# A change to a kernel

A Trainium2 kernel in Tile for eight cores. Each change is traced through the code before it is run; then its result is given, and at the end why.

## The inputs

From the reference program:

~~~python
kernel_name = 'mk_vit_tower_d1_tok_img768_r4_a660a4'
~~~

The reference program's inputs, by name, type and shape, before any split over the cores:

~~~text
x: bfloat16 [64, 3, 96, 96]
L0_tok_W: bfloat16 [768, 192]
L0_attn_W_attn: bfloat16 [576, 192]
L0_attn_b_attn: bfloat16 [576]
L0_attn_W_o: bfloat16 [192, 192]
L0_attn_b_o: bfloat16 [192]
L0_ffn_router_w: bfloat16 [8, 192]
L0_ffn_w1: bfloat16 [8, 192, 768]
L0_ffn_b1: bfloat16 [8, 768]
L0_ffn_w2: bfloat16 [8, 768, 192]
L0_ffn_b2: bfloat16 [8, 192]
~~~

## The kernel

This version passes the check below. Lines that stand in the diff are not repeated here, as marked.

~~~python
# ... lines 1 to 12 stand in the diff
    return {"x": (("core_a", "core_b", "hbm"), None, None, None)}
# ... lines 14 to 20 stand in the diff
            c[32 * j + r, 128 + 64 + r] = 1
            c[32 * j + r, 384:420] = mask[r]
        for r in range(4):
            c[32 * j + r, 256 + 32 + r] = 1
            c[32 * j + r, 256 + 96 + r] = 1
            c[32 * j + r, 420:456] = mask[32 + r]
    return c.astype(ml_dtypes.bfloat16)
def kernel(tc, ins, outs):
    nc = tc.nc
    V, S, G, T, Y = nc.vector, nc.scalar, nc.gpsimd, nc.tensor, nc.sync
    x, Wt = ins["x"], ins["L0_tok_W"]
    Wa, ba, Wo, bo = ins["L0_attn_W_attn"], ins["L0_attn_b_attn"], ins["L0_attn_W_o"], ins["L0_attn_b_o"]
    rw, w1, b1, w2, b2 = (ins["L0_ffn_" + k] for k in ("router_w", "w1", "b1", "w2", "b2"))
    out = outs[0]
# ... lines 35 to 315 stand in the diff
~~~

## The check

Each version is built for the chip and then run in the instruction-level simulator with its race detector on. The run must end, and the outputs must be finite and agree with the reference within bounds. A version can fail by a data race, a semaphore race, a deadlock, NaN or inf, wrong values, a read of memory that it has not written, or a refusal by the build. The simulator fills memory that was never written with NaN and refuses most reads of bytes that still belong to an earlier tile. Tile gives a tile its slot at its first write; tiles of one tag take their slots in the order in which the code first writes them, while other ready work may be reordered; a deadlock over slots is found when the kernel is built.

## Change 1, to the kernel above

~~~diff
--- before.py
+++ after.py
@@ -1,12 +1,13 @@
 import numpy as np
 import ml_dtypes
 from concourse import mybir, bass
+from concourse.replica_groups import get_cc_xor_peer_info
 BF = mybir.dt.bfloat16
 F32 = mybir.dt.float32
 AF = mybir.ActivationFunctionType
 ALU = mybir.AluOpType
 AX = mybir.AxisListType
-NT = 288
+NH = 144
 NEG = -30000.0
 EPS = 1e-5
 def input_shard_spec():
@@ -14,7 +15,8 @@
 def _consts():
     c = np.zeros((128, 456), np.float32)
     c[:, 0:128] = np.eye(128)
-    mask = np.triu(np.full((36, 36), NEG, np.float32), 1)
+    pos = np.arange(36)
+    mask = np.where(pos[None, :] > pos[:, None], NEG, 0.0)
     for j in range(4):
         for r in range(32):
             c[32 * j + r, 128 + r] = 1
@@ -35,281 +37,356 @@
     cdram = nc.inline_tensor(_consts())
     with (
         tc.sbuf_pool(name="sb", bufs=1) as sb,
-        tc.sbuf_pool(name="hp", bufs=2) as hp,
-        tc.psum_pool(name="ps", bufs=6) as ps,
+        tc.sbuf_pool(name="hp", bufs=3) as hp,
+        tc.psum_pool(name="ps", bufs=2) as ps,
+        tc.psum_pool(name="pd", bufs=2) as pd,
         tc.psum_pool(name="pacc", bufs=1) as pacc,
     ):
         def bank(name, dt=F32):
             return ps.tile([128, 512 if dt == F32 else 1024], dt, name=name, tag="bank")
-        xs = sb.tile([128, 4, 6, 96], BF, name="xs")
-        wt = sb.tile([128, 16, 192], BF, name="wt")
+        def dbank(name, dt=F32):
+            return pd.tile([128, 2, 512 if dt == F32 else 1024], dt, name=name, tag="dbank")
+        xs = sb.tile([72, 2, 16, 6, 16], BF, name="xs")
+        xg = sb.tile([72, 2, 2, 6, 8, 16], BF, name="xg")
+        wt = sb.tile([128, 2, 3, 192], BF, name="wt")
         cst = sb.tile([128, 456], BF, name="cst")
         wa = sb.tile([96, 6, 192], BF, name="wa")
         wo = sb.tile([96, 2, 192], BF, name="wo")
         rwt = sb.tile([8, 192], BF, name="rwt")
-        V.memset(xs[:], 0.0)
-        V.memset(wt[:], 0.0)
+        xd = x.rearrange("(hf b) c (gy py) w -> hf (b c gy) (py w)", hf=2, py=16)
         for hf in range(2):
-            for c in range(3):
-                eng = (Y, S)[hf]
-                for b in range(4):
-                    eng.dma_start(
-                        out=xs[64 * hf + 16 * c:64 * hf + 16 * c + 16, b],
-                        in_=x[4 * hf + b, c].rearrange("(gy py) w -> py gy w", py=16))
-        for hf in range(2):
-            for c in range(3):
-                Y.dma_start(
-                    out=wt[64 * hf + 16 * c:64 * hf + 16 * c + 16],
-                    in_=Wt.rearrange("(py px c) e -> c py px e", py=16, px=16)[c])
+            Y.dma_start(out=xs[:, hf].rearrange("p a b c -> p (a b c)"), in_=xd[hf])
         S.dma_start(out=cst[:], in_=cdram[:, :])
-        S.dma_start(out=wa[:], in_=Wa.rearrange("(k p) i -> p k i", p=96))
-        S.dma_start(out=wo[:], in_=Wo.rearrange("(k p) i -> p k i", p=96))
-        S.dma_start(out=rwt[:], in_=rw[:, :])
-        ident = cst[:, 0:128]
-        WAT = sb.tile([97, 2, 3, 12, 32], BF, name="WAT")
+        S.dma_start(out=wt[:].rearrange("p h c e -> p h (c e)"),
+                    in_=Wt.rearrange("(h p c) e -> p h (c e)", h=2, c=3))
+        G.dma_start(out=wa[:], in_=Wa.rearrange("(k p) i -> p k i", p=96))
+        WAT = sb.tile([97, 2, 2, 12, 32], BF, name="WAT")
         WVT = sb.tile([97, 2, 192], BF, name="WVT")
         WOT = sb.tile([97, 2, 192], BF, name="WOT")
         RT = sb.tile([96, 2, 8], BF, name="RT")
         V.memset(WAT[:], 0.0)
-        Y.dma_start(out=WAT[96:97, 1, 0:2, :, 0:16],
+        G.dma_start(out=WAT[96:97, 1, :, :, 0:16],
                     in_=ba[0:384].rearrange("(o t h d) -> o t h d", o=1, t=2, h=12))
-        Y.dma_start(out=WVT[96:97, 1, :], in_=ba[384:576].rearrange("(o d) -> o d", o=1))
-        Y.dma_start(out=WOT[96:97, 1, :], in_=bo.rearrange("(o d) -> o d", o=1))
-        w1s = sb.tile([97, 2, 8, 768], BF, name="w1s")
+        G.dma_start(out=WVT[96:97, 1, :], in_=ba[384:576].rearrange("(o d) -> o d", o=1))
+        G.dma_start(out=wo[:], in_=Wo.rearrange("(k p) i -> p k i", p=96))
+        G.dma_start(out=WOT[96:97, 1, :], in_=bo.rearrange("(o d) -> o d", o=1))
+        G.dma_start(out=rwt[:], in_=rw[:, :])
+        w1s = sb.tile([97, 2, 8, 128, 6], BF, name="w1s")
         w2s = sb.tile([128, 8, 6, 192], BF, name="w2s")
         b2s = sb.tile([8, 192], BF, name="b2s")
-        G.dma_start(out=w1s[96:97, 1], in_=b1.rearrange("(o e) f -> o e f", o=1))
         G.dma_start(out=b2s[:], in_=b2[:, :])
+        G.dma_start(out=w1s[96:97, 1].rearrange("o e p k -> o e (p k)"), in_=b1.rearrange("(o e) f -> o e f", o=1))
         for e in range(8):
-            G.dma_start(out=w1s[0:96, :, e, :], in_=w1[e].rearrange("(k p) f -> p k f", p=96))
-            G.dma_start(out=w2s[:, e], in_=w2[e].rearrange("(k p) c -> p k c", p=128))
-        for k in range(2):
-            pt = bank("pwa", BF)
-            for r in range(6):
-                T.transpose(pt[0:96, r * 96:(r + 1) * 96], wa[:, r, k * 96:(k + 1) * 96], ident[0:96, 0:96])
-            S.copy(WAT[0:96, k, 0:2, :, 0:16], pt[0:96, 0:384].rearrange("p (t h d) -> p t h d", t=2, h=12))
-            S.copy(WVT[0:96, k, :], pt[0:96, 384:576])
-            pt = bank("pwo", BF)
-            for r in range(2):
-                T.transpose(pt[0:96, r * 96:(r + 1) * 96], wo[:, r, k * 96:(k + 1) * 96], ident[0:96, 0:96])
-            T.transpose(pt[0:96, 192:200], rwt[:, k * 96:(k + 1) * 96], ident[0:8, 0:8])
-            S.copy(WOT[0:96, k, :], pt[0:96, 0:192])
-            S.copy(RT[:, k, :], pt[0:96, 192:200])
-        h = sb.tile([72, 4, 192], F32, name="h")
-        hn = sb.tile([72, 4, 192], BF, name="hn")
-        hnT = sb.tile([97, 2, 288], BF, name="hnT")
-        V.memset(hnT[96:97, :, :], 1.0)
-        epsT = sb.tile([128, 1], F32, name="epsT")
-        V.memset(epsT[:], EPS)
-        def layernorm(src, dst, stats, mv, rstd):
-            for g in range(4):
-                V.bn_stats(out=stats[:, g, :], in_=src(g))
-                V.bn_aggr(out=mv[:, g, :], in_=stats[:, g, :])
-            S.activation(rstd[:], mv[:, :, 1], AF.Ln, bias=epsT[0:72, :])
-            S.activation(rstd[:], rstd[:], AF.Exp, scale=-0.5)
-            for g in range(4):
-                V.tensor_scalar(dst[:, g, :], src(g), mv[:, g, 0:1], rstd[:, g:g + 1], ALU.subtract, ALU.mult)
-        def to_T(src, dst):
-            for g in range(4):
-                pt = bank("ptr", BF)
+            Y.dma_start(out=w1s[0:96, :, e].rearrange("p k a b -> p k (a b)"),
+                        in_=w1[e].rearrange("(k p) f -> p k f", p=96))
+            Y.dma_start(out=w2s[:, e], in_=w2[e].rearrange("(p k) c -> p k c", k=6))
+        ident = cst[:, 0:128]
+        nhalf = sb.tile([128, 8], F32, name="nhalf")
+        G.memset(nhalf[:], -0.5)
+        P = sb.tile([128, 4, 12, 64], BF, name="P")
+        G.memset(P[:].bitcast(F32), 0.0)
+        S.preload_act_table(AF.Exp)
+        def weights_T():
+            for k in range(2):
+                pt = bank("pwa", BF)
+                for r in range(6):
+                    T.transpose(pt[0:96, r * 96:(r + 1) * 96], wa[:, r, k * 96:(k + 1) * 96], ident[0:96, 0:96])
+                S.copy(WAT[0:96, k, :, :, 0:16], pt[0:96, 0:384].rearrange("p (t h d) -> p t h d", t=2, h=12))
+                V.tensor_copy(WVT[0:96, k, :], pt[0:96, 384:576])
+        def weights_T2():
+            for k in range(2):
+                pt = bank("pwo", BF)
+                for r in range(2):
+                    T.transpose(pt[0:96, r * 96:(r + 1) * 96], wo[:, r, k * 96:(k + 1) * 96], ident[0:96, 0:96])
+                T.transpose(pt[0:96, 192:200], rwt[:, k * 96:(k + 1) * 96], ident[0:8, 0:8])
+                S.copy(WOT[0:96, k, :], pt[0:96, 0:192])
+                S.copy(RT[:, k, :], pt[0:96, 192:200])
+        H = [dict() for _ in range(2)]
+        for hf in range(2):
+            d = H[hf]
+            d["h"] = sb.tile([72, 2, 192], F32, name=f"h{hf}")
+            d["hnT"] = sb.tile([97, 2, NH + 32], BF, name=f"hnT{hf}")
+            d["yT"] = sb.tile([97, 2, NH], BF, name=f"yT{hf}")
+            d["hn2T"] = sb.tile([97, 2, NH], BF, name=f"hn2T{hf}")
+            d["Vs"] = sb.tile([128, 2, 12, 17], BF, name=f"Vs{hf}")
+            d["QT"] = sb.tile([128, 3 * NH + 32], BF, name=f"QT{hf}")
+            d["KT"] = sb.tile([128, 3 * NH], BF, name=f"KT{hf}")
+            d["h2"] = sb.tile([72, 2, 192], F32, name=f"h2{hf}")
+            d["h2T"] = sb.tile([96, 2, NH], BF, name=f"h2T{hf}")
+            d["xT"] = sb.tile([128, 2, 3, 4, 6, 6], BF, name=f"xT{hf}")
+            G.memset(d["hnT"][:], 0.0)
+            G.memset(d["hnT"][96:97], 1.0)
+            G.memset(d["yT"][96:97], 1.0)
+            G.memset(d["hn2T"][96:97], 1.0)
+            G.memset(d["Vs"][:], 1.0)
+            G.memset(d["QT"][:, 3 * NH:], 0.0)
+        def rstd_of(mv, name):
+            r = sb.tile([72, 2], F32, name=name)
+            G.tensor_scalar(r[:], mv[:, :, 1], EPS, None, ALU.add)
+            G.tensor_tensor(r[:], r[:], nhalf[0:72, 0:2], ALU.pow)
+            return r
+        def to_T(src, dst, name):
+            pt = bank(name, BF)
+            for k in range(2):
+                for g in range(2):
+                    T.transpose(pt[0:96, (2 * k + g) * 72:(2 * k + g + 1) * 72],
+                                src[:, g, k * 96:(k + 1) * 96], ident[0:72, 0:72])
+            S.copy(dst[0:96, :, 0:NH], pt[0:96, 0:2 * NH].rearrange("p (k t) -> p k t", k=2))
+        def embed_T(hf):
+            d = H[hf]
+            for ph in range(2):
+                (V.tensor_copy if ph == 0 else S.copy)(
+                    xg[:, hf, ph], xs[:, hf, 8 * ph:8 * ph + 8].rearrange("p a g b -> p g a b"))
+                pt = bank("pxt", BF)
+                for gx in range(6):
+                    T.transpose(pt[:, gx * 72:(gx + 1) * 72], xg[:, hf, ph, gx].rearrange("p a b -> p (a b)"), ident[0:72, 0:72])
+                for c in range(3):
+                    src = pt[:, 0:432].rearrange("p (gx b c gy) -> p c b gy gx", gx=6, b=4, c=3)[:, c]
+                    (V.tensor_copy if c != 1 else S.copy)(d["xT"][:, ph, c], src)
+        def embed(hf):
+            d = H[hf]
+            hn = sb.tile([72, 2, 192], BF, name=f"hn{hf}")
+            st = sb.tile([72, 2, 6], F32, name=f"st{hf}")
+            mv = sb.tile([72, 2, 2], F32, name=f"mv{hf}")
+            pe = bank("pe")
+            for g in range(2):
+                n = 0
+                for ph in range(2):
+                    for c in range(3):
+                        T.matmul(pe[0:72, g * 192:(g + 1) * 192],
+                                 lhsT=d["xT"][:, ph, c, 2 * g:2 * g + 2].rearrange("p b x y -> p (b x y)"),
+                                 rhs=wt[:, ph, c, :], start=(n == 0), stop=(n == 5))
+                        n += 1
+                S.copy(d["h"][:, g, :], pe[0:72, g * 192:(g + 1) * 192])
+                V.bn_stats(out=st[:, g, :], in_=pe[0:72, g * 192:(g + 1) * 192])
+                V.bn_aggr(out=mv[:, g, :], in_=st[:, g, :])
+            rs = rstd_of(mv, f"rs{hf}")
+            for g in range(2):
+                V.tensor_scalar(hn[:, g, :], d["h"][:, g, :], mv[:, g, 0:1], rs[:, g:g + 1], ALU.subtract, ALU.mult)
+            to_T(hn, d["hnT"], "phn")
+        def qkv(hf):
+            d = H[hf]
+            hnT = d["hnT"]
+            for t in range(2):
+                pq = bank("pq")
+                for c in range(3):
+                    for k in range(2):
+                        kk = 96 + k
+                        T.matmul(pq[:, c * NH:(c + 1) * NH],
+                                 lhsT=WAT[0:kk, k, t, 4 * c:4 * c + 4, :].rearrange("p h d -> p (h d)"),
+                                 rhs=hnT[0:kk, k, 0:NH], start=(k == 0), stop=(k == 1))
+                if t == 0:
+                    S.mul(d["QT"][:, 0:3 * NH], pq[:, 0:3 * NH], 0.25)
+                else:
+                    V.tensor_copy(d["KT"][:], pq[:, 0:3 * NH])
+            pv = bank("pv")
+            for p in range(2):
+                for i in range(2):
+                    img = 2 * p + i
+                    for k in range(2):
+                        kk = 96 + k
+                        T.matmul(pv[64 * p:64 * p + 64, i * 192:(i + 1) * 192],
+                                 lhsT=hnT[0:kk, k, img * 36:img * 36 + 64], rhs=WVT[0:kk, k, :],
+                                 start=(k == 0), stop=(k == 1))
+            V.tensor_copy(d["Vs"][:, :, :, 0:16], pv[:, 0:384].rearrange("p (i h d) -> p i h d", i=2, h=12))
+        def attn(hf):
+            d = H[hf]
+            QT, KT = d["QT"], d["KT"]
+            PT = sb.tile([128, 4, 3, 128], BF, name=f"PT{hf}")
+            Pv = P[:, :, 6 * hf:6 * hf + 6, :]
+            sbk = [dbank("psS"), dbank("psS")]
+            for m in range(2):
+                for j in range(4):
+                    r0 = 32 * j
+                    T.matmul(sbk[j // 2][:, j % 2, 0:216].rearrange("p (n k) -> p n k", k=36),
+                             lhsT=cst[r0:r0 + 32, 128 + 128 * m:256 + 128 * m],
+                             rhs=cst[r0:r0 + 32, 384 + 36 * m:420 + 36 * m].unsqueeze(1).to_broadcast([32, 6, 36]),
+                             start=(m == 0), stop=False, tile_position=(r0, 0), skip_group_check=True)
+            for jp in range(2):
+                for hh in range(3):
+                    for p in range(2):
+                        n = 2 * hh + p
+                        for i in range(2):
+                            img = 2 * p + i
+                            o = hh * NH + img * 36
+                            for jj in range(2):
+                                r0 = 32 * (2 * jp + jj)
+                                T.matmul(sbk[jp][64 * i:64 * i + 64, jj, n * 36:(n + 1) * 36],
+                                         lhsT=QT[r0:r0 + 32, o:o + 64], rhs=KT[r0:r0 + 32, o:o + 36],
+                                         start=False, stop=True, tile_position=(r0, 64 * i), skip_group_check=True)
+            for jp in range(2):
+                mx = sb.tile([128, 2, 6], F32, name=f"mx{hf}{jp}")
+                Dd = sb.tile([128, 2, 6, 36], F32, name=f"Dd{hf}{jp}")
+                sv = sbk[jp][:, :, 0:216].rearrange("p j (n k) -> p j n k", k=36)
+                V.tensor_reduce(mx[:], sv, AX.X, ALU.max)
+                V.tensor_tensor(Dd[:], sv, mx[:].unsqueeze(3).to_broadcast([128, 2, 6, 36]), ALU.subtract)
+                S.activation(Pv[:, 2 * jp:2 * jp + 2, :, 0:36], Dd[:], AF.Exp)
+                pt = bank("ppt", BF)
+                for jj in range(2):
+                    j = 2 * jp + jj
+                    for hh in range(3):
+                        T.transpose(pt[:, (3 * jj + hh) * 128:(3 * jj + hh + 1) * 128],
+                                    Pv[:, j, 2 * hh:2 * hh + 2, :].rearrange("p n k -> p (n k)"), ident[:])
+                S.copy(PT[:, 2 * jp:2 * jp + 2].rearrange("p j h q -> p (j h q)"), pt[:, 0:768])
+            y = sb.tile([128, 2, 192], BF, name=f"y{hf}")
+            pys = dbank("py")
+            for hd in range(12):
+                hh, j = hd // 4, hd % 4
+                for i in range(2):
+                    for p in range(2):
+                        T.matmul(pys[64 * i:64 * i + 64, p, hd * 17:(hd + 1) * 17],
+                                 lhsT=PT[64 * p:64 * p + 36, j, hh, 64 * i:64 * i + 64],
+                                 rhs=d["Vs"][64 * p:64 * p + 36, i, hd, :], start=True, stop=True)
+            rc = sb.tile([128, 2, 12], F32, name=f"rc{hf}")
+            yv = pys[:, :, 0:204].rearrange("p a (h d) -> p a h d", h=12)
+            V.reciprocal(rc[:], yv[:, :, :, 16])
+            V.tensor_tensor(y[:].rearrange("p a (h d) -> p a h d", h=12), yv[:, :, :, 0:16],
+                            rc[:].unsqueeze(3).to_broadcast([128, 2, 12, 16]), ALU.mult)
+            pt = bank("pyt", BF)
+            for p in range(2):
                 for k in range(2):
-                    T.transpose(pt[0:96, k * 72:(k + 1) * 72], src[:, g, k * 96:(k + 1) * 96], ident[0:72, 0:72])
-                S.copy(dst[0:96, :, g * 72:(g + 1) * 72], pt[0:96, 0:144].rearrange("p (k t) -> p k t", k=2))
-        for g in range(4):
-            p0 = 64 * (g // 2)
-            pe = bank("pe")
-            for px in range(16):
-                xv = xs[p0:p0 + 48, 2 * (g % 2):2 * (g % 2) + 2].rearrange(
-                    "p b gy (gx px) -> p (b gy gx) px", px=16)
-                T.matmul(pe[0:72, 0:192], lhsT=xv[:, :, px], rhs=wt[p0:p0 + 48, px, :],
-                         start=(px == 0), stop=(px == 15))
-            S.copy(h[:, g, :], pe[0:72, 0:192])
-        st1 = sb.tile([72, 4, 6], F32, name="st1")
-        mv1 = sb.tile([72, 4, 2], F32, name="mv1")
-        rs1 = sb.tile([72, 4], F32, name="rs1")
-        layernorm(lambda g: h[:, g, :], hn, st1, mv1, rs1)
-        to_T(hn, hnT)
-        QT = sb.tile([128, 3, 288], BF, name="QT")
-        KT = sb.tile([128, 3, 288], BF, name="KT")
-        for t, dst in ((0, QT), (1, KT)):
-            for c in range(3):
-                pq = bank("pq")
+                    T.transpose(pt[0:96, (2 * p + k) * 128:(2 * p + k + 1) * 128],
+                                y[:, p, k * 96:(k + 1) * 96], ident[:])
+            for p in range(2):
+                S.copy(d["yT"][0:96, :, p * 72:(p + 1) * 72].rearrange("p k (i q) -> p k i q", i=2),
+                       pt[0:96, p * 256:(p + 1) * 256].rearrange("p (k i q) -> p k i q", k=2, i=2)[:, :, :, 0:36])
+        def post(hf):
+            d = H[hf]
+            hn2 = sb.tile([72, 2, 192], BF, name=f"hn2{hf}")
+            h2b = sb.tile([72, 2, 192], BF, name=f"h2b{hf}")
+            st = sb.tile([72, 2, 6], F32, name=f"st2{hf}")
+            mv = sb.tile([72, 2, 2], F32, name=f"mv2{hf}")
+            h2 = d["h2"]
+            for p in range(2):
+                po = bank("po")
                 for k in range(2):
                     kk = 96 + k
-                    T.matmul(pq[:, 0:288], lhsT=WAT[0:kk, k, t, 4 * c:4 * c + 4, :].rearrange("p h d -> p (h d)"),
-                             rhs=hnT[0:kk, k, :], start=(k == 0), stop=(k == 1))
-                if t == 0:
-                    S.mul(dst[:, c, :], pq[:, 0:288], 0.25)
-                else:
-                    V.tensor_copy(dst[:, c, :], pq[:, 0:288])
-        Vs = sb.tile([100, 4, 12, 17], BF, name="Vs")
-        V.memset(Vs[:], 1.0)
-        for hb in range(2):
-            pv = bank("pv")
-            for b in range(2):
-                for i in range(2):
-                    img = 2 * (2 * hb + b) + i
+                    T.matmul(po[0:72, 0:192], lhsT=d["yT"][0:kk, k, p * 72:(p + 1) * 72], rhs=WOT[0:kk, k, :],
+                             start=(k == 0), stop=(k == 1))
+                V.tensor_tensor(h2[:, p, :], po[0:72, 0:192], d["h"][:, p, :], ALU.add)
+                V.bn_stats(out=st[:, p, :], in_=h2[:, p, :])
+                V.bn_aggr(out=mv[:, p, :], in_=st[:, p, :])
+            rs = rstd_of(mv, f"rs2{hf}")
+            for p in range(2):
+                V.tensor_scalar(hn2[:, p, :], h2[:, p, :], mv[:, p, 0:1], rs[:, p:p + 1], ALU.subtract, ALU.mult)
+            to_T(hn2, d["hn2T"], "phn2")
+            G.tensor_copy(h2b[:], h2[:])
+            to_T(h2b, d["h2T"], "ph2")
+        io = sb.tile([72, 8], F32, name="io")
+        G.iota(io[:], pattern=[[1, 8]], base=0, channel_multiplier=0, allow_small_or_imprecise_dtypes=True)
+        def router(hf):
+            d = H[hf]
+            n = lambda s: f"{s}{hf}"
+            lg = sb.tile([72, 2, 8], F32, name=n("lg"))
+            pl = bank("pl")
+            for g in range(2):
+                for k in range(2):
+                    T.matmul(pl[0:72, g * 8:(g + 1) * 8], lhsT=d["hn2T"][0:96, k, g * 72:(g + 1) * 72],
+                             rhs=RT[:, k, :], start=(k == 0), stop=(k == 1))
+            V.tensor_copy(lg[:], pl[0:72, 0:16].rearrange("p (g e) -> p g e", g=2))
+            m8 = sb.tile([72, 2, 8], F32, name=n("m8"))
+            i8 = sb.tile([72, 2, 8], mybir.dt.uint32, name=n("i8"))
+            i8f = sb.tile([72, 2, 8], F32, name=n("i8f"))
+            for g in range(2):
+                V.max(out=m8[:, g, :], in_=lg[:, g, :])
+                V.max_index(out=i8[:, g, :], in_max=m8[:, g, :], in_values=lg[:, g, :])
+            V.tensor_copy(i8f[:], i8[:])
+            th = sb.tile([72, 2], F32, name=n("th"))
+            g1 = sb.tile([72, 2, 2], F32, name=n("g1"))
+            V.tensor_tensor(th[:], m8[:, :, 0], m8[:, :, 1], ALU.subtract)
+            S.activation(th[:], th[:], AF.Tanh, scale=0.5)
+            V.tensor_scalar(g1[:, 0, :], th[:], 0.5, 0.5, ALU.mult, ALU.add)
+            V.tensor_scalar(g1[:, 1, :], th[:], -0.5, 0.5, ALU.mult, ALU.add)
+            gates = sb.tile([72, 2, 2, 8], F32, name=n("gates"))
+            gb = sb.tile([72, 2, 8], BF, name=n("gb"))
+            for r in range(2):
+                V.tensor_tensor(gates[:, r], i8f[:, :, r:r + 1].to_broadcast([72, 2, 8]),
+                                io[:].unsqueeze(1).to_broadcast([72, 2, 8]), ALU.is_equal)
+                V.tensor_tensor(gates[:, r], gates[:, r], g1[:, r, :].unsqueeze(2).to_broadcast([72, 2, 8]), ALU.mult)
+            V.tensor_tensor(gb[:], gates[:, 0], gates[:, 1], ALU.add)
+            gT = sb.tile([8, NH], BF, name=n("gT"))
+            pt = bank("pgt", BF)
+            for g in range(2):
+                T.transpose(pt[0:8, g * 72:(g + 1) * 72], gb[:, g, :], ident[0:72, 0:72])
+            V.tensor_copy(gT[:], pt[0:8, 0:NH])
+            gB = sb.tile([128, 8, NH], BF, name=n("gB"))
+            for e0 in range(0, 8, 3):
+                ne = min(3, 8 - e0)
+                pg = bank("pg")
+                for e in range(ne):
+                    T.matmul(pg[:, e * NH:(e + 1) * NH], lhsT=ident[0:8, e0 + e:e0 + e + 1].to_broadcast([8, 128]),
+                             rhs=gT[:], start=True, stop=True)
+                V.tensor_copy(gB[:, e0:e0 + ne, :], pg[:, 0:ne * NH].rearrange("p (e t) -> p e t", e=ne))
+            d["gT"], d["gB"] = gT, gB
+        def moe(hf):
+            d = H[hf]
+            hn2T, gT, gB = d["hn2T"], d["gT"], d["gB"]
+            acc = pacc.tile([128, 512], F32, name=f"acc{hf}")
+            for k in range(2):
+                T.matmul(acc[0:96, k * NH:(k + 1) * NH], lhsT=b2s[:, k * 96:(k + 1) * 96], rhs=gT[:],
+                         start=(k == 0), stop=False, skip_group_check=True)
+            for e in range(8):
+                hT = hp.tile([128, 2, 3, NH], BF, name="hT")
+                hG = hp.tile([128, 2, 3, NH], BF, name="hG")
+                p1 = dbank("p1")
+                for f in range(6):
                     for k in range(2):
                         kk = 96 + k
-                        T.matmul(pv[64 * b:64 * b + 36, i * 192:(i + 1) * 192],
-                                 lhsT=hnT[0:kk, k, img * 36:(img + 1) * 36], rhs=WVT[0:kk, k, :],
-                                 start=(k == 0), stop=(k == 1))
-            for b in range(2):
-                V.tensor_copy(Vs[64 * b:64 * b + 36, 2 * hb:2 * hb + 2, :, 0:16],
-                              pv[64 * b:64 * b + 36, 0:384].rearrange("p (i h d) -> p i h d", i=2, h=12))
-        P = sb.tile([100, 4, 12, 64], BF, name="P")
-        G.memset(P[:], 0.0)
-        Dd = sb.tile([100, 4, 12, 36], F32, name="Dd")
-        mx = sb.tile([100, 4, 12], F32, name="mx")
-        PT = sb.tile([128, 24, 100], BF, name="PT")
-        for j in range(4):
-            r0 = 32 * j
-            psj = bank("psS")
-            for m in range(2):
-                T.matmul(psj[0:100, 0:432].rearrange("p (n k) -> p n k", k=36),
-                         lhsT=cst[r0:r0 + 32, 128 + 128 * m:228 + 128 * m],
-                         rhs=cst[r0:r0 + 32, 384 + 36 * m:420 + 36 * m].unsqueeze(1).to_broadcast([32, 12, 36]),
-                         start=(m == 0), stop=False, tile_position=(r0, 0), skip_group_check=True)
-            for hh in range(3):
-                for p in range(4):
-                    n = 4 * hh + p
-                    for i in range(2):
-                        img = 2 * p + i
-                        T.matmul(psj[64 * i:64 * i + 36, n * 36:(n + 1) * 36],
-                                 lhsT=QT[r0:r0 + 32, hh, img * 36:(img + 1) * 36],
-                                 rhs=KT[r0:r0 + 32, hh, img * 36:(img + 1) * 36],
-                                 start=False, stop=True, tile_position=(r0, 64 * i), skip_group_check=True)
-            sv = psj[0:100, 0:432].rearrange("p (n k) -> p n k", k=36)
-            V.tensor_reduce(mx[:, j, :], sv, AX.X, ALU.max)
-            V.tensor_tensor(Dd[:, j], sv, mx[:, j, :].unsqueeze(2).to_broadcast([100, 12, 36]), ALU.subtract)
-            S.activation(P[:, j, :, 0:36], Dd[:, j], AF.Exp)
-            pt = bank("ppt", BF)
-            for m in range(6):
-                T.transpose(pt[:, m * 100:(m + 1) * 100],
-                            P[:, j, 2 * m:2 * m + 2, :].rearrange("p n k -> p (n k)"), ident[0:100, 0:100])
-            V.tensor_copy(PT[:, 6 * j:6 * j + 6, :], pt[:, 0:600].rearrange("p (m q) -> p m q", m=6))
-        y = sb.tile([100, 4, 192], BF, name="y")
-        rc = sb.tile([100, 4, 12], F32, name="rc")
-        G.memset(y[:], 0.0)
-        for b in range(2):
-            py = bank("py")
-            for pp in range(2):
-                p = 2 * pp + b
-                for hd in range(12):
-                    hh, j = hd // 4, hd % 4
-                    blk = 6 * j + (4 * hh + p) // 2
-                    for i in range(2):
-                        T.matmul(py[64 * i:64 * i + 36, (pp * 12 + hd) * 17:(pp * 12 + hd + 1) * 17],
-                                 lhsT=PT[64 * b:64 * b + 36, blk, 64 * i:64 * i + 36],
-                                 rhs=Vs[64 * b:64 * b + 36, 2 * pp + i, hd, :],
-                                 start=True, stop=True)
-            for i in range(2):
-                r = slice(64 * i, 64 * i + 36)
-                yv = py[r, 0:408].rearrange("p (a h d) -> p a h d", a=2, h=12)
-                rcv = rc[r].rearrange("p (a b) h -> p a b h", b=2)[:, :, b, :]
-                V.reciprocal(rcv, yv[:, :, :, 16])
-                V.tensor_tensor(
-                    y[r].rearrange("p (a b) (h d) -> p a b h d", b=2, h=12)[:, :, b],
-                    yv[:, :, :, 0:16], rcv.unsqueeze(3).to_broadcast([36, 2, 12, 16]), ALU.mult)
-        yT = sb.tile([97, 2, 288], BF, name="yT")
-        V.memset(yT[96:97, :, :], 1.0)
-        h2 = sb.tile([72, 4, 192], F32, name="h2")
-        for p in range(4):
-            pt = bank("pyt", BF)
-            for k in range(2):
-                T.transpose(pt[0:96, k * 100:(k + 1) * 100], y[:, p, k * 96:(k + 1) * 96], ident[0:100, 0:100])
-            for i in range(2):
-                S.copy(yT[0:96, :, p * 72 + 36 * i:p * 72 + 36 * i + 36],
-                       pt[0:96, 0:200].rearrange("p (k q) -> p k q", k=2)[:, :, 64 * i:64 * i + 36])
-            po = bank("po")
-            for k in range(2):
-                kk = 96 + k
-                T.matmul(po[0:72, 0:192], lhsT=yT[0:kk, k, p * 72:(p + 1) * 72], rhs=WOT[0:kk, k, :],
-                         start=(k == 0), stop=(k == 1))
-            V.tensor_tensor(h2[:, p, :], po[0:72, 0:192], h[:, p, :], ALU.add)
-        hn2 = sb.tile([72, 4, 192], BF, name="hn2")
-        h2b = sb.tile([72, 4, 192], BF, name="h2b")
-        hn2T = sb.tile([97, 2, 288], BF, name="hn2T")
-        h2T = sb.tile([96, 2, 288], BF, name="h2T")
-        V.memset(hn2T[96:97, :, :], 1.0)
-        st2 = sb.tile([72, 4, 6], F32, name="st2")
-        mv2 = sb.tile([72, 4, 2], F32, name="mv2")
-        rs2 = sb.tile([72, 4], F32, name="rs2")
-        layernorm(lambda g: h2[:, g, :], hn2, st2, mv2, rs2)
-        to_T(hn2, hn2T)
-        V.tensor_copy(h2b[:], h2[:])
-        to_T(h2b, h2T)
-        lg = sb.tile([72, 4, 8], F32, name="lg")
-        pl = bank("pl")
-        for g in range(4):
-            for k in range(2):
-                T.matmul(pl[0:72, g * 8:(g + 1) * 8], lhsT=hn2T[0:96, k, g * 72:(g + 1) * 72], rhs=RT[:, k, :],
-                         start=(k == 0), stop=(k == 1))
-        V.tensor_copy(lg[:], pl[0:72, 0:32].rearrange("p (g e) -> p g e", g=4))
-        m8 = sb.tile([72, 4, 8], F32, name="m8")
-        i8 = sb.tile([72, 4, 8], mybir.dt.uint32, name="i8")
-        i8f = sb.tile([72, 4, 8], F32, name="i8f")
-        io = sb.tile([72, 8], F32, name="io")
-        G.iota(io[:], pattern=[[1, 8]], base=0, channel_multiplier=0, allow_small_or_imprecise_dtypes=True)
-        for g in range(4):
-            V.max(out=m8[:, g, :], in_=lg[:, g, :])
-            V.max_index(out=i8[:, g, :], in_max=m8[:, g, :], in_values=lg[:, g, :])
-        V.tensor_copy(i8f[:], i8[:])
-        th = sb.tile([72, 4], F32, name="th")
-        g1 = sb.tile([72, 2, 4], F32, name="g1")
-        V.tensor_tensor(th[:], m8[:, :, 0], m8[:, :, 1], ALU.subtract)
-        S.activation(th[:], th[:], AF.Tanh, scale=0.5)
-        V.tensor_scalar(g1[:, 0, :], th[:], 0.5, 0.5, ALU.mult, ALU.add)
-        V.tensor_scalar(g1[:, 1, :], th[:], -0.5, 0.5, ALU.mult, ALU.add)
-        gates = sb.tile([72, 2, 4, 8], F32, name="gates")
-        gb = sb.tile([72, 4, 8], BF, name="gb")
-        for r in range(2):
-            V.tensor_tensor(gates[:, r], i8f[:, :, r:r + 1].to_broadcast([72, 4, 8]),
-                            io[:].unsqueeze(1).to_broadcast([72, 4, 8]), ALU.is_equal)
-            V.tensor_tensor(gates[:, r], gates[:, r], g1[:, r, :].unsqueeze(2).to_broadcast([72, 4, 8]), ALU.mult)
-        V.tensor_tensor(gb[:], gates[:, 0], gates[:, 1], ALU.add)
-        gT = sb.tile([8, 288], BF, name="gT")
-        pt = bank("pgt", BF)
-        for g in range(4):
-            T.transpose(pt[0:8, g * 72:(g + 1) * 72], gb[:, g, :], ident[0:72, 0:72])
-        V.tensor_copy(gT[:], pt[0:8, 0:288])
-        gB = sb.tile([128, 8, 288], BF, name="gB")
-        for e in range(8):
-            pg = bank("pg")
-            T.matmul(pg[:, 0:288], lhsT=ident[0:8, e:e + 1].to_broadcast([8, 128]), rhs=gT[:], start=True, stop=True)
-            V.tensor_copy(gB[:, e, :], pg[:, 0:288])
-        acc = [pacc.tile([128, 512], F32, name=f"acc{k}") for k in range(2)]
-        for k in range(2):
-            T.matmul(acc[k][0:96, 0:288], lhsT=b2s[:, k * 96:(k + 1) * 96], rhs=gT[:], start=True, stop=False)
-        for e in range(8):
-            hT = hp.tile([128, 6, 288], BF, name="hT")
-            hG = hp.tile([128, 6, 288], BF, name="hG")
-            for f in range(6):
-                p1 = bank("p1")
+                        T.matmul(p1[:, f // 3, (f % 3) * NH:(f % 3 + 1) * NH], lhsT=w1s[0:kk, k, e, :, f],
+                                 rhs=hn2T[0:kk, k, :], start=(k == 0), stop=(k == 1))
+                S.activation(hT[:].rearrange("p a b t -> p a (b t)"), p1[:, :, 0:3 * NH], AF.Gelu)
+                for a in range(2):
+                    V.tensor_tensor(hG[:, a], hT[:, a], gB[:, e:e + 1, :].to_broadcast([128, 3, NH]), ALU.mult)
+                for f in range(6):
+                    for k in range(2):
+                        T.matmul(acc[0:96, k * NH:(k + 1) * NH], lhsT=w2s[:, e, f, k * 96:(k + 1) * 96],
+                                 rhs=hG[:, f // 3, f % 3], start=False, stop=(e == 7 and f == 5),
+                                 skip_group_check=True)
+            oT = sb.tile([96, 2, NH], BF, name=f"oT{hf}")
+            V.tensor_tensor(oT[:], acc[0:96, 0:2 * NH].rearrange("p (k t) -> p k t", k=2), d["h2T"][:], ALU.add)
+            mine = sb.tile([72, 2, 192], BF, name=f"mine{hf}")
+            pt = bank("pot", BF)
+            for j in range(2):
                 for k in range(2):
-                    kk = 96 + k
-                    T.matmul(p1[:, 0:288], lhsT=w1s[0:kk, k, e, f * 128:(f + 1) * 128], rhs=hn2T[0:kk, k, :],
-                             start=(k == 0), stop=(k == 1))
-                S.activation(hT[:, f, :], p1[:, 0:288], AF.Gelu)
-                V.tensor_tensor(hG[:, f, :], hT[:, f, :], gB[:, e, :], ALU.mult)
-            for f in range(6):
-                for k in range(2):
-                    T.matmul(acc[k][0:96, 0:288], lhsT=w2s[:, e, f, k * 96:(k + 1) * 96], rhs=hG[:, f, :],
-                             start=False, stop=(e == 7 and f == 5))
-        oT = sb.tile([96, 2, 288], BF, name="oT")
-        for k in range(2):
-            V.tensor_tensor(oT[:, k, :], acc[k][0:96, 0:288], h2T[:, k, :], ALU.add)
-        mine = sb.tile([96, 576], BF, name="mine")
-        pt = bank("pot", BF)
-        for j in range(3):
-            for k in range(2):
-                T.transpose(pt[0:96, j * 192 + k * 96:j * 192 + (k + 1) * 96],
-                            oT[:, k, :].rearrange("p (t j) -> p t j", j=3)[:, :, j], ident[0:96, 0:96])
-        V.tensor_copy(mine[:], pt[0:96, 0:576])
-        every = sb.tile([96, 8, 576], BF, name="every")
-        with tc.collective(replica_groups=[list(range(8))], shared_outs=[every[:]], sems=1) as cc:
-            (recv,) = cc.sems
-            inc = cc.remote_dma_broadcast_einops(every[:], mine[:], remote_sem=recv, repeat="R p f -> S p R f")
-            cc.wait_inc(recv, inc, acquire=[every[:]])
-        ov = out.rearrange("(r b) n c -> r (b n c)", r=8).rearrange("r (p f) -> p r f", p=96)
-        Y.dma_start(out=ov, in_=every[:])
+                    T.transpose(pt[0:72, j * 192 + k * 96:j * 192 + (k + 1) * 96],
+                                oT[:, k, :].rearrange("p (q j) -> p j q", j=2)[:, j],
+                                ident[0:96, 0:96])
+            V.tensor_copy(mine[:].rearrange("p j c -> p (j c)"), pt[0:72, 0:384])
+            d["mine"] = mine
+        every = [sb.tile([72, 7, 384], BF, name=f"every{hf}") for hf in range(2)]
+        ov = out.rearrange("(r hf b) n c -> hf r (b n c)", r=8, hf=2).rearrange("hf r (p f) -> hf p r f", p=72)
+        for hf in range(2):
+            G.memset(every[hf][:], 0.0)
+        embed_T(0)
+        weights_T()
+        embed(0)
+        embed_T(1)
+        embed(1)
+        qkv(0)
+        weights_T2()
+        attn(0)
+        qkv(1)
+        post(0)
+        attn(1)
+        post(1)
+        router(0)
+        router(1)
+        with tc.collective(replica_groups=[list(range(8))], shared_outs=[e[:] for e in every], sems=2) as cc:
+            for hf in range(2):
+                moe(hf)
+                mine = H[hf]["mine"][:].rearrange("p j c -> p (j c)")
+                Y.dma_start(out=ov[hf][:, 0, :], in_=mine)
+                for arm in tc.SwitchCoreId([mybir.EngineType.Pool], n=128):
+                    base, rank = arm.logical - arm.logical % 8, arm.logical % 8
+                    if rank:
+                        peer = get_cc_xor_peer_info(arm.logical % 128, rank, node_id_4=arm.node_id_4)
+                        cc.remote_dma(every[hf][:, rank - 1, :], mine, remote_sem=cc.sems[hf],
+                                      pid=peer.peer_pid, routing_id=peer.peer_routing_id,
+                                      dma_engine_mask=peer.peer_dma_mask)
+                    else:
+                        inc = sum(bin(get_cc_xor_peer_info((base + r) % 128, r, node_id_4=arm.node_id_4).peer_dma_mask).count("1")
+                                  for r in range(1, 8))
+                        if hf == 0:
+                            cc.wait_entry_barrier(synchronizes=[e[:] for e in every])
+                        cc.wait_inc(cc.sems[hf], inc, acquire=[every[hf][:]])
+                Y.dma_start(out=ov[hf][:, 1:8, :], in_=every[hf][:])
~~~

### Trace

1. The diff, in order.
- Header: imports `get_cc_xor_peer_info`; `NT = 288` becomes `NH = 144`; the mask is built with `np.where`.
- Pools: `hp` 3; `ps` 2 single banks; `pd` 2 double banks; `pacc`.
- Loads: `xs`, `wt`, `w1s`, `w2s` get new layouts; queues move among Y, S and G.
- Setup: `P`, `nhalf` and per-half tiles in `H[hf]`; LayerNorm uses G `pow`.
- Compute: embed, qkv, attn, post, router and moe run per half (4 images, 144 tokens).
- Exchange: a broadcast becomes sends in `SwitchCoreId` arms, with two semaphores and `every` of seven slots.

2. Mask: `np.where(pos[None] > pos[:, None], NEG, 0.0)` gives NEG strictly above the diagonal, as `np.triu(..., 1)` did. Same values.

3. PSUM: `ps` has 2 × 1 bank; `pd` holds [128,2,512] F32 = 4 KiB, so 2 × 2 banks; `acc0` and `acc1` take one each. That is 2+4+2 = 8, exactly the eight the Trainium skill's PSUM page gives. Can slots deadlock? In `attn`, `sbk` takes both `dbank` slots; `pys` is first written after both have been read by reduce and subtract. `ppt` cycles with its copy out. No tile waits on a later one.

4. Input load. `xd[hf]` merges (b c gy) = 4·3·6 = 72 partitions and (py w) = 1536 elements; `xs[:, hf]` holds 16·6·16 = 1536. For ph=0, `xg` takes py 0..7 as (gx, py, px); each transpose is [72,128] to [128,72], rows py·16+px. The source view `(gx b c gy)` to `c b gy gx` fills `xT[:, ph, c]` of [4,6,6]. Weights `"(h p c) e"` give p = (py%8)·16+px, matching the rows. The token order is b, gy, gx. It agrees.

5. Are there unwritten reads from widening to 64 rows? V uses columns `img*36:img*36+64`; last img=3 gives 108..172 of 176. `G.memset(d["hnT"][:], 0.0)` covers 144..175. Q uses `o:o+64`; last o = 288+108 = 396, end 460 of 464; `G.memset(d["QT"][:, 3 * NH:], 0.0)` covers the tail. All 128 rows of QT come from `WAT`, whose padding is zeroed. Closed.

6. Attention banks. The mask matmul for j writes `sbk[j // 2][:, j % 2]`: j=0 bank 0 of the first, j=1 bank 1, j=2 and 3 the second tile's. Each row tile `r0 = 32*j` therefore owns one bank; the PSUM page says that different row tiles are not able to access the same PSUM bank at the same time. The m=0 start clears all four quadrants and writes columns 0..215; later matmuls accumulate. Rows 36..63 get a zero mask and finite scores, so no NaN arises.

7. PV. The pair `2*hh:2*hh+2` is p=0,1, so the transpose places keys on rows 64p+k and queries on 64i+q. `PT[64*p:64*p+36, ..., 64*i:64*i+64]` meets `Vs[64*p.., i, hd]`, whose `pv` rows came from img 2p+i. The output is bank `p`, rows 64i, so row tiles again have separate banks. Column 16 of `Vs` stays 1, so the reciprocal sees a sum of at least about 1. `P` columns 36..63 are zero from the bitcast memset. All 128 rows of `pys` are written.

8. `yT` takes `(k i q)` with q 0..35 into p·72+i·36: tokens of images 2p, 2p+1, matching `h[:, p]`. Bias rows at partition 96 are set to 1 for `hnT`, `yT`, `hn2T`.

9. LayerNorm: `rstd_of` forms (var+eps)^(-0.5) on G from SBUF tiles; `nhalf[0:72, 0:2]` is memset. GpSimd touches no PSUM here. The Trainium skill does not say whether this engine takes `pow`; nothing printed denies it.

10. Router: `pg` holds 3·144 = 432 columns for e0 = 0 and 3, and 288 for e0 = 6, filling eight experts. Gate shapes [72,2,8] match.

11. Does the shared `acc` bank lose a sum? k=0 with `start=True` clears the bank's bits in quadrants 0..2 and writes columns 0..143. k=1 with `start=False` finds clear bits in 144..287 and overwrites. Both wait for the same `b2s` and `gT` and issue in code order. From e=0 on all accumulate. The PSUM page lists this idiom: one `first_mm` per bank, with disjoint columns.

12. FFN layout: `w1s[..., :, f]` selects hidden unit p·6+f; `w2s` is `"(p k) c"` with k=6, the same unit; the bias row is `(p k)` too. The Gelu reads two banks, 432 columns each. `w1` and `w2` move from G to Y, and HWDGE cannot cast; x, Wt and the attention weights went to BF tiles over Y and S in the passing code, so bf16 inputs fit.

13. Result: `mine[q, j, c]` is token 2q+j, so partition q carries 384 flat elements; `ov` splits 144·192 into 72 × 384. It agrees.

14. Exchange. A core of nonzero rank sends to XOR peer `logical ^ rank`, which is base, rank 0. Rank 1 writes slot 0, rank 7 slot 6. Core 0 sums the seven senders' mask popcounts for each half and waits on its own `cc.sems[hf]`, so halves cannot meet each other's increments. Can a send land before core 0's memset? The memset precedes the collective with `shared_outs`, and core 0, which never sends, takes `wait_entry_barrier`; the earlier broadcast had no explicit barrier, so sends evidently carry theirs. The internals are not printed. `wait_inc(..., acquire=[every[hf][:]])` orders core 0's final output DMA.

15. What do other cores output? Core 3 writes its own data to r=0 and zeros to r=1..7. Core 0 writes r=0 its own and r=1..7 from ranks 1..7, the complete ordered result. The memset makes the other cores' reads defined. Whether their outputs are compared is not printed; `input_shard_spec` names inputs only. The explicit asymmetric structure fits a result taken from core 0.

16. Weighing: compute, slots, banks and layouts close. The riskiest access is the remote write into `every[hf]` on core 0, closed by the collective's entry and `wait_inc`. The remaining doubt is wrong values, should every core's output count, and a smaller one about the build's view of G `pow`. The forecast is a pass.

Verdict before the run: it passes the check (chance of passing: 70 in 100).

### Result

The version passed the check.

## Why change 1 passed

A near version read memory that it had not written, or went out of bounds:

~~~text
concourse.bass_interp.WorkerFailure: Worker process crashed during simulation: 6 (exit code 1)
Worker 6 raised RuntimeError: Attempt to read data for sbuf tensor every0_192 (id: 43) accessed memory that's uninitialized
~~~

From that version to this one:

~~~diff
--- before.py
+++ after.py
@@ -356,4 +356,6 @@
         every = [sb.tile([72, 7, 384], BF, name=f"every{hf}") for hf in range(2)]
         ov = out.rearrange("(r hf b) n c -> hf r (b n c)", r=8, hf=2).rearrange("hf r (p f) -> hf p r f", p=72)
+        for hf in range(2):
+            G.memset(every[hf][:], 0.0)
         embed_T(0)
         weights_T()
~~~

The easiest place to break is the last output copy, `Y.dma_start(out=ov[hf][:, 1:8, :], in_=every[hf][:])`. It stands after the arms, so every core runs it.

The sends do not fill `every` on every core. A core of nonzero `rank` sends to the peer at XOR distance `rank`, which is rank 0 of its group of eight. Only rank 0 is a target, and its seven slots `rank - 1` (0 to 6) are all written. On the other seven cores no remote write arrives and, apart from the fill named next, no line writes the tile.

The line that keeps the read right is `G.memset(every[hf][:], 0.0)`, run for both halves before the collective. The near version differs only by that loop. Its message names worker 6 and `every0`, so half 0 was read there uninitialised; the copy quoted above is the only printed line that reads the tile. The deciding rule, a refusal to read memory never written, comes from the check's statement and from the message.

On rank 0 the zeros must not overwrite arriving data. There `cc.wait_entry_barrier(synchronizes=[e[:] for e in every])` and `cc.wait_inc(..., acquire=[every[hf][:]])` stand between the fill and the read. `wait_inc` holds no engine here: this core's later accesses to the acquired buffer wait for the count, and the output copy is one. How the entry barrier keeps a peer's send behind the fill is not printed.

The trace in hindsight. The forecast was right. Step 15 decided it: it saw that seven cores receive nothing and that "The memset makes the other cores' reads defined", which is what the near run shows. Step 16 instead ranked the remote write into rank 0 as riskiest.

Step 14's "sends evidently carry theirs" was a guess from the earlier broadcast, and step 9's view of `pow` on `G` rested on no rule.

The result settles that the build takes that `pow`, that the HWDGE loads of `w1` and `w2` are accepted, and that zeros in the other cores' outputs do not fail the comparison. It settles nothing about a chip.

To carry over. When a broadcast to all cores becomes sends to one core, list for each core who writes the receive tile, and check that any read left outside the arms has a local write before it on the cores that receive nothing.
